# Reweighting how the row-max score tiles are spread over the steps of an attention turn

A Trainium2 kernel in raw Bass, reviewed for correctness before it was run.

## The reference

~~~python
import numpy as np
import jax
import jax.numpy as jnp
def _softmax(x, axis=-1):
    return jax.nn.softmax(x, axis=axis)
def _gelu(x):
    return jax.nn.gelu(x, approximate=True)
def _silu(x):
    return jax.nn.silu(x)
def _sigmoid(x):
    return jax.nn.sigmoid(x)
def _layernorm(x, axis=-1, eps=1e-05):
    m = jnp.mean(x, axis=axis, keepdims=True)
    v = jnp.var(x, axis=axis, keepdims=True)
    return (x - m) / jnp.sqrt(v + eps)
def _scatter_add(tgt, idx, src, axis=0):
    return tgt.at[idx].add(src)
def _segment_sum(src, seg, n):
    return jax.ops.segment_sum(src, seg, n)
kernel_name = 'mk_macaron_d1_jaxref_r4_e17090'
def setup_inputs(seed: int=0):
    np.random.seed(seed)
    _w = jnp.asarray
    def _L0_attn_setup():
        import jax, jax.numpy as jnp
        import numpy as np
        H = 16
        def _alibi_slopes(n):
            start = 2.0 ** (-2.0 ** (-(np.log2(n) - 3)))
            return np.array([start * start ** i for i in range(n)], dtype=np.float32)
        key = jax.random.key(seed)
        ks = jax.random.split(key, 6)
        B, L, C = (2, 512, 256)
        scale = 0.02
        return {'q': jax.random.normal(ks[0], (B, L, C), dtype=jnp.float32), 'Wq': jax.random.normal(ks[1], (C, C), dtype=jnp.float32) * scale, 'Wk': jax.random.normal(ks[2], (C, C), dtype=jnp.float32) * scale, 'Wv': jax.random.normal(ks[3], (C, C), dtype=jnp.float32) * scale, 'Wo': jax.random.normal(ks[4], (C, C), dtype=jnp.float32) * scale, 'bo': jax.random.normal(ks[5], (C,), dtype=jnp.float32) * scale}
    _L0_attn_in = _L0_attn_setup()
    def _L0_ffn_setup():
        import jax, jax.numpy as jnp
        import numpy as np
        DIM = 256
        HIDDEN = 768
        SCALE = 1.0 / 127.0
        def _dequant(w_int, dtype):
            return w_int.astype(dtype) * jnp.asarray(SCALE, dtype)
        key = jax.random.key(seed)
        k_x, k_g, k_u, k_d = jax.random.split(key, 4)
        x = jax.random.normal(k_x, (4, 512, DIM), dtype=jnp.float32)
        w_gate = jax.random.randint(k_g, (HIDDEN, DIM), -127, 128, dtype=jnp.int32)
        w_up = jax.random.randint(k_u, (HIDDEN, DIM), -127, 128, dtype=jnp.int32)
        w_down = jax.random.randint(k_d, (DIM, HIDDEN), -127, 128, dtype=jnp.int32)
        return {'x': x, 'w_gate': w_gate, 'w_up': w_up, 'w_down': w_down}
    _L0_ffn_in = _L0_ffn_setup()
    _d = {'L0_attn_q': _L0_attn_in['q'], 'L0_attn_Wq': _L0_attn_in['Wq'], 'L0_attn_Wk': _L0_attn_in['Wk'], 'L0_attn_Wv': _L0_attn_in['Wv'], 'L0_attn_Wo': _L0_attn_in['Wo'], 'L0_attn_bo': _L0_attn_in['bo'], 'L0_ffn_w_gate': _L0_ffn_in['w_gate'], 'L0_ffn_w_up': _L0_ffn_in['w_up'], 'L0_ffn_w_down': _L0_ffn_in['w_down']}
    _x0 = _d['L0_attn_q']
    _d['L0_attn_q'] = jax.random.normal(jax.random.fold_in(jax.random.key(seed), 1), (8, 512, 256), dtype=_x0.dtype)
    del _x0
    return _d
def reference(L0_attn_q, L0_attn_Wq, L0_attn_Wk, L0_attn_Wv, L0_attn_Wo, L0_attn_bo, L0_ffn_w_gate, L0_ffn_w_up, L0_ffn_w_down):
    def _L0_attn_ref(q, Wq, Wk, Wv, Wo, bo):
        import jax, jax.numpy as jnp
        import numpy as np
        H = 16
        def _alibi_slopes(n):
            start = 2.0 ** (-2.0 ** (-(np.log2(n) - 3)))
            return np.array([start * start ** i for i in range(n)], dtype=np.float32)
        B, L, C = q.shape
        D = C // H
        inv_sqrt_d = jnp.asarray(D, q.dtype) ** (-0.5)
        def proj(x, W):
            return (x @ W.T).reshape(B, L, H, D).transpose(0, 2, 1, 3)
        qh, kh, vh = (proj(q, Wq), proj(q, Wk), proj(q, Wv))
        pos = jnp.arange(L)
        rel = jnp.abs(pos[None, :] - pos[:, None]).astype(q.dtype)
        slopes = jnp.asarray(_alibi_slopes(H), dtype=q.dtype)
        bias = (-slopes)[:, None, None] * rel
        scores = jnp.einsum('bhld,bhsd->bhls', qh, kh) * inv_sqrt_d + bias[None]
        attn = jax.nn.softmax(scores, axis=-1)
        out = jnp.einsum('bhls,bhsd->bhld', attn, vh)
        out = out.transpose(0, 2, 1, 3).reshape(B, L, C)
        return out @ Wo.T + bo
    def _L0_ffn_ref(x, w_gate, w_up, w_down):
        import jax, jax.numpy as jnp
        import numpy as np
        DIM = 256
        HIDDEN = 768
        SCALE = 1.0 / 127.0
        def _dequant(w_int, dtype):
            return w_int.astype(dtype) * jnp.asarray(SCALE, dtype)
        wg = _dequant(w_gate, x.dtype)
        wu = _dequant(w_up, x.dtype)
        wd = _dequant(w_down, x.dtype)
        gate = jnp.einsum('bsd,hd->bsh', x, wg)
        up = jnp.einsum('bsd,hd->bsh', x, wu)
        h = jax.nn.silu(gate) * up
        return jnp.einsum('bsh,dh->bsd', h, wd)
    x = L0_attn_q
    x = x + 0.5 * _L0_ffn_ref(_layernorm(x, axis=-1), L0_ffn_w_gate, L0_ffn_w_up, L0_ffn_w_down)
    x = x + _L0_attn_ref(_layernorm(x, axis=-1), L0_attn_Wq, L0_attn_Wk, L0_attn_Wv, L0_attn_Wo, L0_attn_bo)
    x = x + 0.5 * _L0_ffn_ref(_layernorm(x, axis=-1), L0_ffn_w_gate, L0_ffn_w_up, L0_ffn_w_down)
    return x
_drawn_inputs = setup_inputs
def setup_inputs(seed=0):
    import zlib
    import numpy as np
    out = dict(_drawn_inputs(seed))
    spreads = {}
    factors = {'L0_attn_Wq': 35.652,
     'L0_attn_Wk': 35.332,
     'L0_attn_Wv': 34.73,
     'L0_attn_Wo': 34.803,
     'L0_attn_bo': 64.0}
    for name, (base, spread) in spreads.items():
        noise = np.random.default_rng([zlib.crc32(name.encode()), seed]).standard_normal(out[name].shape)
        drawn = base * np.exp(spread * noise) if base else spread * noise
        out[name] = jnp.asarray(drawn.astype(out[name].dtype))
    for name, factor in factors.items():
        out[name] = (out[name] * factor).astype(out[name].dtype)
    return out
~~~

## The kernel before

This version passed the check below.

Parts that the change does not touch are left out, as marked.

~~~python
from contextlib import ExitStack
import numpy as np
import concourse.bass as bass
from concourse import mybir
F32 = mybir.dt.float32
F32R = mybir.dt.float32r
I32 = mybir.dt.int32
ALU = mybir.AluOpType
ACT = mybir.ActivationFunctionType
P = 128
B, L, C = 8, 512, 256
H, D = 16, 16
FF = 768
TT = L // P
KC = C // P
FT = FF // P
QH = 4
NQ = H // QH
STEPS = 2 * TT
SEG = 64
NSEG = L // SEG
ROW_BIAS = 4 * D
ROW_MAX = ROW_BIAS + 4 * NSEG
ROWS = ROW_MAX + 2
PUTS = 16 * 4
DEQ = float(np.float32(1.0 / 127.0))
EXACT = 4096.0
EPS = 1e-5
MAGIC = float(0x5F3759DF)
NEWTON = 3
LINKS = 3 + 3 * NEWTON
LN_OPS = TT + TT + LINKS
def slopes():
    start = 2.0 ** (-2.0 ** (-(np.log2(H) - 3)))
    return np.array([start * start ** i for i in range(H)], dtype=np.float32)
def hi_lo(a):
    a = np.asarray(a, np.float32)
    u = a.view(np.uint32)
    hi = ((u + 0x7FF + ((u >> 12) & 1)) & np.uint32(0xFFFFF000)).view(np.float32)
    return hi, a - hi
def tables():
    s = slopes()
    pos = np.arange(L, dtype=np.float64)
    centre = SEG * np.arange(NSEG) + (SEG - 1) / 2
    inside = (np.arange(L)[None, :] // SEG) == np.arange(NSEG)[:, None]
    one = inside.astype(np.float32)
    off = np.where(inside, pos[None, :] - centre[:, None], 0.0).astype(np.float32)
    qb = np.zeros((4 * NSEG, H, L), np.float32)
    for h in range(H):
        a_hi, a_lo = hi_lo(one * s[h])
        b_hi, b_lo = hi_lo(off * s[h])
        qb[:, h] = np.concatenate([a_hi, a_lo, b_hi, b_lo])
    dist = (-np.abs(pos[None, :] - centre[:, None])).astype(np.float32)
    sign = np.sign(pos[None, :] - centre[:, None]).astype(np.float32)
    kb = np.concatenate([dist, dist, sign, sign, np.ones((2, L), np.float32)])
    j, i = np.arange(P)[:, None], np.arange(P)[None, :]
    t = SEG * (i // SEG) + (SEG - 1) / 2
    over = (i // SEG == j // SEG) & ((i > t) == (j > t)) & (np.abs(i - t) > np.abs(j - t))
    excess = np.where(over, 2.0 * np.abs(i - j), 0.0)
    diag = np.exp(-s.astype(np.float64)[None, :, None] * excess[:, None, :]).astype(np.float32)
    return {"q_bias": qb, "k_bias": kb, "diag_table": diag, "eye_table": np.eye(P, dtype=np.float32)}
FILLS = {
    (0, 3): "heads3_prev", (0, 5): "max1", (0, 6): "xt0_next", (0, 7): "xt1_next",
    (1, 1): "turn1_prev", (1, 2): "qk0_next", (1, 3): "qk1_next", (1, 5): "heads0", (1, 6): "max2",
    (1, 7): "qk2_next",
    (2, 1): "qk3_next", (2, 2): "v0_next", (2, 3): "heads1", (2, 5): "max3", (2, 6): "v1_next",
    (2, 7): "out0_prev",
    (3, 1): "out1_prev", (3, 3): "heads2", (3, 5): "max0_next", (3, 7): "turn0",
}
ALL_FILLS = list(FILLS.values())
FILLS_BEFORE = ["qk0_next", "qk1_next", "qk2_next", "qk3_next", "v0_next", "v1_next", "max0_next"]
FIRST_FILLS = [f for f in ALL_FILLS if not f.endswith("_prev")]
LAST_FILLS = [f for f in ALL_FILLS if not f.endswith("_next") or f.startswith("xt")]
TAIL_FILLS = ["heads3_prev", "turn1_prev", "out0_prev", "out1_prev"]
WEIGHT_SCORES, WEIGHT_VALUES = 2, 4.4
WEIGHTS = {"heads": 2, "max": 2, "turn": 2, "xt": 2, "qk": 6, "v": 6, "out": 6}
MAX_TILES = 2 * NQ * STEPS
MAX_LEAD = 28
def pieces(n, s):
    if s % 2 == 0:
        return ("scores", "half0", "half1")
    if (n, s - 1) in FILLS:
        return ("scores", "values", "half0", "half1")
    return ("scores", "half0", "half1", "values")
def spread_tiles():
    def weight(n, s, piece):
        if piece.startswith("half"):
            return WEIGHTS[FILLS[n, s].split("_")[0][:-1]] / 2 if (n, s) in FILLS else 0
        return WEIGHT_SCORES if piece == "scores" else WEIGHT_VALUES
    steps = [(n, s) for n in range(NQ) for s in range(STEPS)]
    whole = sum(weight(n, s, piece) for n, s in steps for piece in pieces(n, s))
    done, made, out = 0.0, 0, {}
    for n, s in steps:
        out[n, s] = []
        for piece in pieces(n, s):
            done += weight(n, s, piece)
            until = int(MAX_TILES * done / whole + 1e-6)
            out[n, s].append(until - made)
            made = until
    assert made == MAX_TILES
    return out
TILES_AT = spread_tiles()
SPLIT, HEADS, OUT = ("xt", "qk", "turn"), ("heads",), ("out",)
STAGED = SPLIT + HEADS + OUT
def count_before(b, name, kinds):
    def of(fills):
        return len([f for f in fills if f.startswith(kinds)])
    def at(fills):
        return of(fills[:fills.index(name)])
    if isinstance(b, int):
        if b < 0:
            return at(FILLS_BEFORE)
        if b == 0:
            return of(FILLS_BEFORE) + at(FIRST_FILLS)
        if b >= B - 1:
            until = of(FILLS_BEFORE) + of(FIRST_FILLS) + (B - 2) * of(ALL_FILLS)
            return until + (at(LAST_FILLS) if b == B - 1 else of(LAST_FILLS) + at(TAIL_FILLS))
    return b * of(ALL_FILLS) + (of(FILLS_BEFORE) + of(FIRST_FILLS) - of(ALL_FILLS) + at(ALL_FILLS))
def fill_no(b, name):
    return count_before(b, name, ("",))
def slot_of(b, name):
    assert len([f for f in ALL_FILLS if f.startswith(STAGED)]) % 2 == 0
    return count_before(b if isinstance(b, int) else 1, name, STAGED) % 2
def two_before(b, name):
    def of(fills):
        return [f for f in fills if f.startswith(STAGED)]
    if isinstance(b, int) and b < 0:
        fills, earlier = of(FILLS_BEFORE), []
    elif isinstance(b, int) and b == 0:
        fills, earlier = of(FIRST_FILLS), of(FILLS_BEFORE)
    elif isinstance(b, int) and b == B - 1:
        fills, earlier = of(LAST_FILLS), of(ALL_FILLS)
    elif isinstance(b, int) and b >= B:
        fills, earlier = TAIL_FILLS, of(LAST_FILLS)
    else:
        fills, earlier = of(ALL_FILLS), of(ALL_FILLS)
        assert of(FIRST_FILLS)[-2:] == earlier[-2:]
    i = fills.index(name)
    if i >= 2:
        return b, fills[i - 2]
    return (b - 1, earlier[i - 2]) if earlier else None
def build_program(nc, d_x, d_wgu, d_wdn, d_watt, d_bo, d_qb, d_kb, d_diag, d_eye, d_out):
    d_parts = nc.dram_tensor("parts_scratch", (NQ, 2, QH * D, 4, L), F32).ap()
    with ExitStack() as ctx:
        def sem(name):
            return ctx.enter_context(nc.semaphore(name))
        cursor = [-(-nc.sbuf_base // 32) * 32]
        def sb(name, shape, dt=F32, at=None):
            size = 4 * int(np.prod(shape[1:]))
            offset = cursor[0] if at is None else at
            if at is None:
                cursor[0] += -(-size // 32) * 32
            assert offset + size <= nc.sbuf_usable_end
            return nc.alloc_sbuf_tensor_at(name, shape, dt, offset=offset)
        def here():
            return cursor[0]
        x_sb = sb("x_sb", [P, B * TT * C])
        wgu_r = sb("wgu_r", [P, KC, 2 * FF], F32R, at=here())
        wgu = sb("wgu", [P, KC, 2 * FF])
        wdn_r = sb("wdn_r", [P, FT, C], F32R, at=here())
        wdn = sb("wdn", [P, FT, C])
        wqkv = sb("wqkv", [P, 2, KC, 3 * C], F32R)
        wo = sb("wo", [P, 2, KC, C], F32R)
        bo = sb("bo", [P, C])
        eye = sb("eye", [P, P])
        diag = sb("diag", [P, H, P])
        q_aug = sb("q_aug", [P, H, L], F32R)
        wgu_i = sb("wgu_i", [P, KC, 2 * FF], I32, at=here())
        wdn_i = sb("wdn_i", [P, FT, C], I32, at=here() + 4 * KC * 2 * FF)
        k_aug = sb("k_aug", [P, H, L], F32R)
        v_aug = sb("v_aug", [P, TT, H, 2 * D])
        xn = sb("xn", [P, TT, C])
        xnt = sb("xnt", [P, 2, KC, L], F32R)
        row_max = sb("row_max", [P, 2, TT, QH])
        max_in = sb("max_in", [P, TT, 2 * QH])
        den = sb("den", [P, 2, TT, QH, 1])
        stats = sb("stats", [P, TT, 6])
        mean_var = sb("mean_var", [P, TT, 2])
        var = sb("var", [P, TT])
        rstd = sb("rstd", [P, TT])
        newton = sb("newton", [P, TT])
        w_max = sb("w_max", [P, 3])
        w_top = sb("w_top", [P, 1])
        beyond = sb("beyond", [P, 1], I32)
        own = here()
        hid = sb("hid", [P, 2, L])
        hid_r = sb("hid_r", [P, 2, FT, L], F32R)
        gated = sb("gated", [P, 2, L])
        w_att = sb("w_att", [P, KC, 4 * C])
        cursor[0] = own
        probs = sb("probs", [P, 2, QH, L])
        parts = sb("parts", [P, 2, 2, 2, L], F32R)
        v_new = sb("v_new", [P, TT, C])
        heads_t = sb("heads_t", [P, L])
        heads = sb("heads", [P, TT, C])
        att_t = sb("att_t", [P, 2, KC, L], F32R)
        max_row = sb("max_row", [2 * QH, L], F32R)
        stage = sb("stage", [P, 2, L])
        ps = ctx.enter_context(nc.psum_tensor("ps", [P, 8, L], F32))
        scores_at, max_at, pv, misc = 0, 4, ps[:, 6, :], ps[:, 7, :]
        gate_at, up_at, turn_at, y_at = 0, 2, 4, 6
        misc_tiles = misc.rearrange("p (t c) -> p t c", t=2)
        x_in = [sem(f"x_loaded{b}") for b in range(B)]
        gu_in, dn_in, eye_in, watt_in, att_in, aug_in, stored = (
            sem(n) for n in ("gu_in", "dn_in", "eye_in", "watt_in", "att_in", "aug_in", "stored"))
        w_ready, w_seen, w_reduced, beyond_ready = (sem(n) for n in ("w_ready", "w_seen", "w_reduced", "beyond_ready"))
        watt_hi, watt_ready, w_general = sem("watt_hi"), sem("watt_ready"), sem("w_general")
        ln_step, xn_ready = sem("ln_step"), sem("xn_ready")
        ffn = [{n: sem(f"{n}_{w}") for n in ("turned", "xnt_ready", "gate_done", "up_done", "gated_ready",
                                             "hid_ready", "hid_hi", "hid_lo", "xnt_hi", "y_done", "y_used")} for w in ("a", "c")]
        ones_set, bo_added = sem("ones_set"), sem("bo_added")
        filled, drained = sem("filled"), sem("drained")
        split_hi = sem("split_hi")
        done = {kinds: sem(f"{kinds[0]}_done") for kinds in (SPLIT, HEADS, OUT)}
        def wait_done(eng, b, name):
            kinds = next(k for k in done if name.startswith(k))
            eng.wait_ge(done[kinds], count_before(b, name, kinds) + 1)
        s1_done, s1_used = sem("s1_done"), sem("s1_used")
        neg_hi, neg_ready = sem("neg_hi"), sem("neg_ready")
        aug_done = [sem(f"aug_done{n}") for n in range(NQ)]
        parts_out = sem("parts_out")
        max_moved = sem("max_moved")
        st_done, exp_done, fixed = sem("st_done"), sem("exp_done"), sem("fixed")
        pv_done, heads_t_ready, den_ready, v_ready = (sem(n) for n in ("pv_done", "heads_t_ready", "den_ready", "v_ready"))
        block = ctx.enter_context(nc.Block())
        def wait(eng, s, value):
            if not (isinstance(value, int) and value <= 0):
                eng.wait_ge(s, value)
        def turns(eng, body):
            body(0)
            with eng.Fori(1, B - 1) as b:
                body(b)
            body(B - 1)
        def first(b):
            return isinstance(b, int) and b == 0
        def last(b):
            return isinstance(b, int) and b == B - 1
        def fills_of(b):
            return FIRST_FILLS if first(b) else LAST_FILLS if last(b) else ALL_FILLS
        def x_of(b, tile, n=1):
            at = b * (TT * C) + tile * C
            return x_sb[:, bass.ds(at, n * C)]
        def fill_parts(b, name):
            base = name.split("_")[0]
            seq = b + 1 if name.endswith("_next") else b - 1 if name.endswith("_prev") else b
            return seq, base[:-1], int(base[-1])
        def hi_and_lo(name):
            base = name.split("_")[0]
            kind, part = base[:-1], int(base[-1])
            if kind == "qk":
                return parts[:, part // 2, part % 2, 0, :], parts[:, part // 2, part % 2, 1, :]
            to = xnt if kind == "xt" else att_t
            return to[:, 0, part, :], to[:, 1, part, :]
        @block.sync
        def _(sp):
            sp.dma_start(x_sb[:, 0:TT * C], d_x[0]).then_inc(x_in[0], 16)
            sp.dma_start(wgu_i[:], d_wgu.rearrange("(k p) n -> p k n", p=P)).then_inc(gu_in, 16)
            sp.dma_start(eye[:], d_eye).then_inc(eye_in, 16)
            sp.dma_start(wdn_i[:], d_wdn.rearrange("(k p) n -> p k n", p=P)).then_inc(dn_in, 16)
            for b in range(1, B):
                sp.dma_start(x_sb[:, b * TT * C:(b + 1) * TT * C], d_x[b]).then_inc(x_in[b], 16)
                if b == 1:
                    sp.dma_start(w_att[:], d_watt.rearrange("(k p) n -> p k n", p=P)).then_inc(watt_in, 16)
            sp.dma_start(bo[:], d_bo.to_broadcast([P, C])).then_inc(att_in, 16)
            sp.dma_start(diag[:], d_diag).then_inc(att_in, 16)
            def put_parts(quad):
                these = slice((quad % 2) * QH * D, (quad % 2 + 1) * QH * D)
                for is_k in range(2):
                    for twice in range(2):
                        rows = slice(twice, 4, 2) if is_k else slice(2 * twice, 2 * twice + 2)
                        sp.dma_start(d_parts[quad, is_k, :, rows, :], parts[these, quad // 2, is_k, :, :].bitcast(F32)
                                     ).then_inc(parts_out, 16)
            def get_rows(quad, count):
                sp.wait_ge(parts_out, PUTS * count)
                for is_k, aug in ((0, q_aug), (1, k_aug)):
                    sp.dma_start(aug[0:ROW_BIAS, quad * QH:(quad + 1) * QH, :].bitcast(F32),
                                 d_parts[quad, is_k].rearrange("(h d) r t -> (d r) h t", h=QH)
                                 ).then_inc(aug_done[quad], 16)
            for quad in range(NQ):
                wait_done(sp, -1, f"qk{2 * (quad // 2) + 1}_next")
                put_parts(quad)
                get_rows(quad, quad + 1)
            def turn(b):
                for n in range(NQ):
                    if not last(b):
                        if n == 0:
                            wait_done(sp, b, "qk1_next")
                            put_parts(0)
                        elif n == 1:
# ... lines 290 to 294 left out
                        sp.wait_ge(st_done, b * (NQ * STEPS) + (n + 1) * STEPS)
                        get_rows(n, NQ * (b + 1) + (n + 1 if n < 2 else NQ))
            turns(sp, turn)
            def store(b):
# ... lines 299 to 304 left out
        def _(pool):
# ... lines 306 to 323 left out
            def place_v(b, quad):
# ... lines 325 to 327 left out
                ).then_inc(v_ready, 1)
            def split(b, name):
                hi, lo = hi_and_lo(name)
                pool.wait_ge(split_hi, count_before(b, name, SPLIT) + 1)
# ... lines 332 to 339 left out
            def take(b, name):
                if name.startswith(SPLIT):
                    split(b, name)
                elif name.startswith("out"):
                    add_out(b, name)
# ... lines 345 to 355 left out
            def turn(b):
                for n in range(NQ):
                    for s in range(STEPS):
# ... lines 359 to 373 left out
                        if not last(b):
# ... lines 375 to 379 left out
                            if (n, s) == (3, 4):
                                place_v(b + 1, 2)
                        name = FILLS.get((n, s))
                        if name in fills_of(b):
                            take(b, name)
# ... lines 385 to 389 left out
        def _(act):
# ... lines 391 to 419 left out
            def drain(b, name):
# ... lines 421 to 423 left out
                if kind in STAGED:
# ... lines 425 to 427 left out
                    nc.scalar.activation(stage[:, slot_of(b, name), :], misc, ACT.Copy,
                                         scale=D ** -0.5 if kind == "qk" and part % 2 == 0 else 1.0
                                         ).then_inc(drained, 1)
                    if kind in SPLIT:
# ... lines 432 to 452 left out
            def turn(b):
                for n in range(NQ):
                    for s in range(STEPS):
# ... lines 456 to 463 left out
                        nc.scalar.activation(probs[:, kt % 2, 2 * pair:2 * pair + 2, :], ps[:, at:at + 2, :],
                                             ACT.Exp).then_inc(exp_done, 1)
                        name = FILLS.get((n, s))
                        if name in fills_of(b):
                            drain(b, name)
# ... lines 469 to 474 left out
        def _(dve):
# ... lines 476 to 480 left out
            def ln_links(no, which):
                for link in which:
# ... lines 483 to 494 left out
                    elif link % 3 == 1:
                        ins = nc.vector.tensor_tensor(newton[:, :], newton[:, :], var[:, :], ALU.mult)
                    else:
                        ins = nc.vector.scalar_tensor_tensor(rstd[:, :], newton[:, :], 1.5, rstd[:, :],
                                                             ALU.add, ALU.mult)
# ... lines 500 to 517 left out
            def ffn_turn(w, b):
                s = ffn[w]
                then = (2 * w * B + b + 1, b + 1) if not last(b) else (B, 0) if w == 0 else None
                for f in range(FT):
                    dve.wait_ge(s["gated_ready"], FT * b + f + 1)
# ... lines 523 to 607 left out
            def turn(b):
                then = (2 * B, 0) if last(b) else (B + b + 1, b + 1)
                made = 0
                for n in range(NQ):
                    for s in range(STEPS):
# ... lines 613 to 639 left out
                        elif (n, s) == (0, 5):
                            ln_apply(*then, (3,))
                        name = FILLS.get((n, s))
                        if name in fills_of(b) and name.startswith(HEADS):
                            divide(b, name)
# ... lines 645 to 649 left out
        def _(pe):
            def matmul(out, lhs, rhs, start, stop, **k):
                return nc.tensor.matmul(out, lhs, rhs, start=start, stop=stop, **k)
            def turn_x(w, b):
                s = ffn[w]
                pe.wait_ge(xn_ready, TT * (2 * w * B + b + 1))
                if w == 1:
                    wait(pe, s["xnt_ready"], 2 * b - 2)
                else:
                    wait(pe, s["xnt_ready"], 2 * b)
                for k in range(KC):
# ... lines 661 to 664 left out
            def ffn_turn(w, b):
                s = ffn[w]
                if w == 0:
                    pe.wait_ge(s["xnt_ready"], 2 * b + 2)
                else:
                    wait(pe, s["xnt_ready"], 2 * b)
                either(lambda weights, r: gate_up(weights[0], r, s, b))
# ... lines 672 to 681 left out
            def gate_up(weights, dtype, s, b):
                for f in range(FT):
                    wait(pe, s["hid_ready"], FT * b + f - 1)
                    for which, at, done in ((0, gate_at, "gate_done"), (1, up_at, "up_done")):
                        w0 = which * FF + f * P
                        for k in range(KC):
                            for part in range(2):
                                moving = xnt[:, part, k, :]
                                ins = matmul(ps[:, at + f % 2, :], weights[:, k, w0:w0 + P],
                                             moving if dtype == F32R else moving.bitcast(F32),
                                             k == 0 and part == 0, k == KC - 1 and part == 1)
                        ins.then_inc(s[done], 1)
            def down(weights, dtype, s, b):
                for f in range(FT):
                    for part in range(2):
                        pe.wait_ge(s["hid_lo" if part else "hid_hi"], FT * b + f + 1)
                        for t in range(TT):
                            out = ps[:, y_at + t // 2, (t % 2) * C:(t % 2 + 1) * C]
                            tokens = hid_r[:, part, f, t * P:(t + 1) * P]
                            ins = matmul(out, tokens if dtype == F32R else tokens.bitcast(F32), weights[:, f, :],
                                         f == 0 and part == 0 and t % 2 == 0, f == FT - 1 and part == 1,
                                         skip_group_check=True)
# ... lines 704 to 717 left out
            def fill(b, name, halves=(0, 1)):
# ... lines 719 to 747 left out
                elif kind == "turn":
                    if halves[0] == 0:
                        wait_done(pe, b, "heads1" if part == 0 else "heads3_prev")
                    for t in tiles:
                        ins = nc.tensor.transpose(misc[:, t * P:(t + 1) * P], heads[:, t, part * P:(part + 1) * P], eye[:])
# ... lines 753 to 792 left out
            def turn(b):
                made = 0
                for n in range(NQ):
                    for s in range(STEPS):
# ... lines 797 to 806 left out
                        ins.then_inc(st_done, 1)
                        name = FILLS.get((n, s))
                        for piece, count in zip(pieces(n, s), TILES_AT[n, s]):
                            if piece == "values" and s > 1:
                                weigh_values(quad_no, n, (s - 3) // 2, b)
                            elif piece == "values" and not (first(b) and n == 0):
                                weigh_values(quad_no - 1, (n - 1) % NQ, TT - 1, b)
                            elif piece.startswith("half") and name in fills_of(b):
                                fill(b, name, (int(piece[-1]),))
                            scores_for_max(b, made, made + count)
                            made += count
# ... lines 818 to 823 left out
def kernel(**inputs):
# ... lines 825 to 839 left out
    args = [nc.dram_tensor(n, a.shape, mybir.dt.from_np(a.dtype), kind="ExternalInput").ap() for n, a in arrays.items()]
    args.append(nc.dram_tensor("x_out", (B, P, TT * C), F32, kind="ExternalOutput").ap())
# ... lines 842 to 845 left out
~~~

## The change

The tensor engine slips 64 score tiles for the running row maxima (36 in the last turn) between the pieces of each attention turn, in proportion to an estimated weight per piece. During the first six steps of quad 0 the vector engine also runs the layernorm for the next batch. The change scales the weights of those steps by `LN_SHARE = 0.7`, so that fewer tiles to reduce arrive there. The rest shift to later steps, and the total stays at `MAX_TILES`.

~~~diff
--- before.py
+++ after.py
@@ -72,8 +72,9 @@
 FIRST_FILLS = [f for f in ALL_FILLS if not f.endswith("_prev")]
 LAST_FILLS = [f for f in ALL_FILLS if not f.endswith("_next") or f.startswith("xt")]
 TAIL_FILLS = ["heads3_prev", "turn1_prev", "out0_prev", "out1_prev"]
 WEIGHT_SCORES, WEIGHT_VALUES = 2, 4.4
+LN_SHARE = 0.7
 WEIGHTS = {"heads": 2, "max": 2, "turn": 2, "xt": 2, "qk": 6, "v": 6, "out": 6}
 MAX_TILES = 2 * NQ * STEPS
 MAX_LEAD = 28
 def pieces(n, s):
@@ -83,11 +84,12 @@
         return ("scores", "values", "half0", "half1")
     return ("scores", "half0", "half1", "values")
 def spread_tiles():
     def weight(n, s, piece):
+        share = LN_SHARE if n == 0 and s < 6 else 1
         if piece.startswith("half"):
-            return WEIGHTS[FILLS[n, s].split("_")[0][:-1]] / 2 if (n, s) in FILLS else 0
-        return WEIGHT_SCORES if piece == "scores" else WEIGHT_VALUES
+            return WEIGHTS[FILLS[n, s].split("_")[0][:-1]] / 2 * share if (n, s) in FILLS else 0
+        return (WEIGHT_SCORES if piece == "scores" else WEIGHT_VALUES) * share
     steps = [(n, s) for n in range(NQ) for s in range(STEPS)]
     whole = sum(weight(n, s, piece) for n, s in steps for piece in pieces(n, s))
     done, made, out = 0.0, 0, {}
     for n, s in steps:
~~~

## The check

The check is the build for the chip, then a run in the instruction-level simulator with its race detector on. The run must end, and the outputs must be finite and agree with the reference within bounds. The ways it can end:

A. it passes
B. a data race: two accesses to the same memory (SBUF, PSUM or DRAM) that nothing orders, a PSUM bank conflict among them
C. a semaphore race: a wait that different increments can meet, or an increment or clear that is not ordered with a wait and can change what the wait sees
D. deadlock or hang: instructions wait on each other for ever, whether the build finds the cycle, the simulator stops, or the run times out
E. NaN or inf turns up in an output or on the way
F. wrong values: finite, but they differ from the reference by more than the check allows
G. a read of memory that was never written or still holds another tile's data, or an access out of bounds
H. the build refuses the kernel: no space, an operand or instruction that the hardware rules do not allow, or a check of the builder such as low-precision accumulation
I. the chip stops the program with an error

## The review, before the run

The change only alters the static table `TILES_AT`. PE visibly consumes it through `scores_for_max(b, made, made + count)`. DVE keeps its own `made`, presumably from the same table. No wait, increment, address or operand is edited, so the question is whether some ordering relied on where a tile used to sit.

**Totals.** The weights summed to 206.4. Steps (0,0) to (0,5) weigh 29.2, so the new sum is 206.4 − 8.76 = 197.64. `done` ends at `whole` up to rounding and `+ 1e-6` covers that, so `assert made == MAX_TILES` holds. Every turn but the last still makes 64 tiles, an even number, so bank parity in banks 4 and 5 and the per-turn semaphore totals are unchanged.

**Direction.** The new running count never exceeds the old one at any piece. Tiles only move later, so waits on next-batch rows (`aug_done`) get easier. The first next-batch tile, index 36, moves from (2,2) to (2,3). What can break is a consumer that needs tiles PE has not yet issued, which would be a deadlock.

**Max fills (least trusted place).** `MAX_LEAD = 28` reads as 28 tiles of the batch being made before its turn, with 16 tiles per quad. PE's transposes for `max1`, `max2`, `max3` and `max0_next` then need 4, 20, 36 and 52 tiles of the turn. Tiles issued before each fill's `half0`:
- (0,5) `max1`: 22.8·0.7 = 15.96, and 64·15.96/197.64 = 5.17, so 5 (was 7). It needs 4.
- (1,6) `max2`: 76.04 gives 24 (was 26). It needs 20.
- (2,5) `max3`: 125.24 gives 40. It needs 36.
- (3,5) `max0_next`: 180.84 gives 58. It needs 52.

The tightest margin is one tile at `max1`. The completing tile also stays in the same step as before: (0,3), (1,3), (2,2) and (3,1). A negation hard-coded to a step in the omitted DVE, Pool or ACT code would therefore still find its tiles.

**Early steps.** New counts are (0,1) [0,0,0,1], (0,2) [1,0,0], (0,3) [0,1,0,1], (0,4) none and (0,5) [1,0,0,1]. Step (0,3), which holds `heads3_prev`, has the same pattern as before. Zero counts already occurred at (0,0).

**PE against DVE in the heads steps.** If DVE divided before reducing the step's tiles, two free banks would allow two tiles before `half1`. The new counts there are 1, 1, 2 and 1 for (0,3), (1,5), (2,3) and (3,3). The old table had 3 at (2,3) and passed.

**Layernorm.** `ln_apply(*then, (3,))` is keyed to `(n, s) == (0, 5)`, not to a tile number. `xt0_next` at (0,6) still follows it. DVE's tiles up to (0,5) are issued by PE before that fill, so there is no cycle.

**Buffer reuse.**
- `max_in`: the next negation comes at tile 19, 35, 51 or 67, while the preceding fill is at 5, 24, 40 or 58. The gap does not shrink.
- `xn`, `heads`: rewritten many tiles after PE's last read, so ordering inherited through `s1_done` survives.
- `q_aug`, `k_aug`: `get_rows` waits on `st_done` for the quad. The max tiles of that quad precede its scores in PE order.
- Banks 4 and 5: tile alternation is unchanged. The PSUM page of the Trainium skill says two engines in one bank and quadrant collide; the `s1_done`/`s1_used` pair that should prevent this is untouched.

**Last turn.** Only 36 tiles belong to a real batch. They finish in (2,2), before `max3` at (2,5), as before.

**Numerics and build.** The same tiles feed the same maxima, so values do not change. Shapes, space and operands are the same. `LN_SHARE` is defined before `spread_tiles()` runs, and `x / 2 * share if … else 0` parses as meant.

The remaining doubt is an omitted line that ties a wait to a particular tile position.

A 92%, B 2%, C 0.5%, D 4%, E 0.3%, F 0.5%, G 0.2%, H 0.4%, I 0.1%

Forecast: A

## The result

The version passed the check.

## An earlier try

An earlier version of this change deadlocked:

~~~text
DeadlockException: Deadlock detected!
simulate(): machine quiescent with 59 timeline(s) still parked — deadlock:
  core 0 I-1024: parked on SemWait { wait: SyncWait { sync_type: semaphore, id: 148, ant_name: Some("filled"), wait_mode: sem_ge_imm, wait_value: Some(8), wait_reg: None }, receive_overhead_ns: 4 }
  core 0 I-139: parked on SemWait { wait: SyncWait { sync_type: semaphore, id: 151, ant_name: Some("xt_done"), wait_mode: sem_ge_imm, wait_value: Some(8), wait_reg: None }, receive_overhead_ns: 0 }
  core 0 I-2406: parked on SemWait { wait: SyncWait { sync_type: semaphore, id: 154, ant_name: Some("s1_done"), wait_mode: sem_ge_imm, wait_value: Some(32), wait_reg: None }, receive_overhead_ns: 7 }
  core 0 I-2408: parked on DeviceAcquire { device: Engine { engine: DVE, component: WAIT_STAGE }, role: OTHER, parts: DeviceParts { mask: 65535, mode: 0 } }
  core 0 I-2410: parked on DeviceAcquire { device: Engine { engine: DVE, component: WAIT_STAGE }, role: OTHER, parts: DeviceParts { mask: 65535, mode: 0 } }
  core 0 I-2412: parked on DeviceAcquire { device: Engine { engine: DVE, component: WAIT_STAGE }, role: OTHER, parts: DeviceParts { mask: 65535, mode: 0 } }
[cut]
~~~

From that version to this one:

~~~diff
--- before.py
+++ after.py
@@ -67,19 +67,19 @@
     (2, 7): "out0_prev",
     (3, 1): "out1_prev", (3, 3): "heads2", (3, 5): "max0_next", (3, 7): "turn0",
 }
 ALL_FILLS = list(FILLS.values())
 FILLS_BEFORE = ["qk0_next", "qk1_next", "qk2_next", "qk3_next", "v0_next", "v1_next", "max0_next"]
 FIRST_FILLS = [f for f in ALL_FILLS if not f.endswith("_prev")]
 LAST_FILLS = [f for f in ALL_FILLS if not f.endswith("_next") or f.startswith("xt")]
 TAIL_FILLS = ["heads3_prev", "turn1_prev", "out0_prev", "out1_prev"]
 WEIGHT_SCORES, WEIGHT_VALUES = 2, 4.4
-LN_SHARE = 0.5
+LN_SHARE = 0.7
 WEIGHTS = {"heads": 2, "max": 2, "turn": 2, "xt": 2, "qk": 6, "v": 6, "out": 6}
 MAX_TILES = 2 * NQ * STEPS
 MAX_LEAD = 28
 def pieces(n, s):
     if s % 2 == 0:
         return ("scores", "half0", "half1")
     if (n, s - 1) in FILLS:
         return ("scores", "values", "half0", "half1")
     return ("scores", "half0", "half1", "values")
~~~

## Which parts matter

Each of these was run through the same check:

- the change without its part at lines 87 to 89 (from `if piece.startswith("half"):`) of the kernel before: passed the check

## Why

The change only rebuilds `TILES_AT`. The main thing that can go wrong is that PE reaches a fill whose input needs row-max tiles that PE itself issues later.

**The tight place: `max1` at (0,5).** There `pieces` gives scores, half0, half1, values. In the loop, `fill(b, name, (int(piece[-1]),))` runs before `scores_for_max(b, made, made + count)` of the same piece. So only tiles through the scores piece precede half0. With 16 tiles per quad and `MAX_LEAD = 28`, quads 0 and 1 end at tile 32, the fourth of turn 0.

The weight up to half0 is 2 + 6.4 + 2 + 8.4 + 2 + 2 = 22.8, giving these counts:
- unscaled: 64·22.8/206.4 = 7.07, so 7 tiles;
- share 0.7: 64·15.96/197.64 = 5.17, so 5 tiles;
- share 0.5: 64·11.4/191.8 = 3.80, so 3 tiles.

Five is enough and three is not.

**The earlier try decides this.** The two versions differ only in `LN_SHARE`. At 0.5 the running count is still 3 after half0 (3.97) and reaches 4 only with half1 (4.14). In code order PE has `max1` half0, then half1, then the fourth tile.

DVE's reduction of that tile precedes the maxima that half0 needs. DVE waits for the tile, and PE, which holds it, waits in the fill for those maxima.

The tool text fits:
- `wait_value: Some(32)` on `s1_done` is 28 + 4. The instructions parked behind it on the DVE wait stage suggest that the waiter is DVE.
- `filled` at 8 is `max1` of turn 0, since `FILLS_BEFORE` holds seven fills and `max1` opens `FIRST_FILLS`.
- `xt_done` at 8 matches SP's `wait_done(sp, b, "qk1_next")` in turn 0. Before it come four qk splits, `xt0_next`, `xt1_next` and `qk0_next`. It is a victim further down.

By the formula the count at half0 reaches 4 for a share of about 0.528 or more. No run at a value between 0.5 and 0.7 is shown.

**Later max fills.** At 0.7, `max2`, `max3` and `max0_next` have 24, 40 and 58 tiles before half0, against needs of 20, 36 and 52. At 0.5 they would still have 23, 39 and 58, so by this count `max1` is the fill that the smaller share breaks.

**Totals.** `done` still ends at `whole`, so `assert made == MAX_TILES` holds. An even 64 tiles per turn, 36 in the last, keeps bank alternation and semaphore totals as they were.

**Data.** Tiles move only later, never earlier. The change touches no wait, address or operand, and the run ended with its race detector on.

**The run without lines 87 to 89** leaves `share` computed but unused. Its table is therefore the old one, and its pass says nothing about the new distribution.

**Not settled.** No wait of PE can be made out in the tool text shown, which is cut, and its fill code for `max` is left out. That half0 is where PE stops is deduced from the counts. No timing is shown, so whether the lighter steps help the layernorm is open.

## On a chip

The pass leaves open whether the shifted tiles shorten a turn on a chip, since nothing shown gives a time. The Trainium skill's PSUM page says that two engines in one bank and quadrant at once end the run with an error. That the unchanged tile semaphores prevent this on silicon rests on the code and the simulator's detector alone.

## The review in hindsight

The forecast was right, and the deciding step was the count under "Max fills": "64·15.96/197.64 = 5.17, so 5 (was 7). It needs 4." It named the one place with a margin of a single tile. The same arithmetic at a share of 0.5 gives 3, and the earlier try deadlocked with a wait on tile 32, which is 28 + 4.

The need of 4 rested on reading `MAX_LEAD = 28` as 28 tiles made before the turn, since the code that consumes it is left out. The review marked this as an assumption, and the earlier try's `wait_value: Some(32)` agrees with it.

It also saw the right direction of risk: tiles only move later, so the main danger is a consumer ahead of its producer. It still checked that no buffer is reused before a delayed tile has been read. No real flaw stands out. It could have solved for the smallest share that still puts four tiles before `max1`, about 0.528, which shows how far 0.7 stands from that edge.

## What to carry to other kernels

When a change only redistributes work over the steps of an in-order engine, compute for every consumer on that engine how many producer items stand before it in program order, and compare with how many it needs. Pay attention to rounding and to whether the item is issued before or after the consumer in the same step. A tuning constant can be a correctness bound: here 0.7 passed and 0.5 deadlocked with everything else equal.
